# A change to a kernel

A Trainium2 kernel in Tile for eight cores. Each change is traced through the code before it is run; then its result is given, and at the end why.

## The inputs

From the reference program:

~~~python
kernel_name = 'mk_seq_preln_d1_jaxref_r8_f33dcc'
~~~

The reference program's inputs, by name, type and shape, before any split over the cores:

~~~text
L0_attn_X: bfloat16 [1, 2048, 256]
L0_attn_ln_g: bfloat16 [256]
L0_attn_ln_b: bfloat16 [256]
L0_attn_Wq: bfloat16 [256, 256]
L0_attn_bq: bfloat16 [256]
L0_attn_Wk: bfloat16 [256, 256]
L0_attn_bk: bfloat16 [256]
L0_attn_Wv: bfloat16 [256, 256]
L0_attn_bv: bfloat16 [256]
L0_attn_Wo: bfloat16 [256, 256]
L0_attn_bo: bfloat16 [256]
L0_ffn_SU_ug: bfloat16 [256]
L0_ffn_SU_dp: bfloat16 [1024]
L0_ffn_Wscale_ug: bfloat16 [2048]
L0_ffn_Wscale_dp: bfloat16 [256]
L0_ffn_W_up: bfloat16 [1024, 256]
L0_ffn_W_gate: bfloat16 [1024, 256]
L0_ffn_W_down: bfloat16 [256, 1024]
~~~

## The kernel

This version passes the check below.

~~~python
import itertools
import numpy as np
import ml_dtypes
import concourse.bass as bass
from concourse import mybir
dt = mybir.dt
AF = mybir.ActivationFunctionType
ALU = mybir.AluOpType
AX = mybir.AxisListType
BF, F32, I32 = dt.bfloat16, dt.float32, dt.int32
G = [list(range(8))]
NEG = -1.0e9
EPS = 1e-5
MARGIN = 280.0
KEYS = 64
LMAX = 1e30
def _had(n):
    h = np.array([[1.0]], np.float32)
    while h.shape[0] < n:
        h = np.block([[h, h], [h, -h]])
    return h
def _blk(a):
    return a.reshape(2, 128, 256).transpose(1, 0, 2).reshape(128, 512)
_CW = {}
NC0 = 128 * 3 + 2
def _consts():
    p = np.arange(128)
    tri = np.where(p[:, None] > p[None, :], NEG, 0.0)
    hm = np.zeros((128, 2), np.float32)
    for h in range(2):
        hm[32 * h:32 * h + 32, h] = 1.0
    half = np.concatenate([np.eye(128)[:, 64 * (r % 2):64 * (r % 2) + 64] for r in range(8)], 1)
    parts = [
        ("ident", np.eye(128)),
        ("tri", tri),
        ("maskq", np.concatenate([tri.T[:, 0:64]] * 2, 1)),
        ("hm", hm),
        ("maskf", tri.T),
        ("H", _blk(_had(256) / 16.0)),
        ("Hp", _had(128)),
        ("Hn", -_had(128)),
        ("half", half),
    ]
    off = 0
    for n, a in parts:
        _CW[n] = (off, off + a.shape[1])
        off += a.shape[1]
    return np.concatenate([a for _, a in parts], 1).astype(np.float32).astype(ml_dtypes.bfloat16)
def input_shard_spec():
    ax = ("core_a", "core_b", "hbm")
    return {
        "L0_attn_Wq": (None, ax),
        "L0_attn_Wk": (None, ax),
        "L0_attn_Wv": (None, ax),
        "L0_attn_bq": (ax,),
        "L0_attn_bk": (ax,),
        "L0_attn_bv": (ax,),
        "L0_ffn_W_up": (ax, None),
        "L0_ffn_W_gate": (ax, None),
        "L0_ffn_W_down": (ax, None),
        "L0_ffn_Wscale_dp": (ax,),
    }
def kernel(tc, ins, outs):
    nc = tc.nc
    V, A, T, P, SY = nc.vector, nc.scalar, nc.tensor, nc.gpsimd, nc.sync
    I = {k.split("_", 1)[1]: v for k, v in ins.items()}
    out = outs[0]
    cdram = nc.inline_tensor(_consts(), name="consts")
    ncw = cdram.shape[1] - 512
    eng = mybir.EngineType
    with (
        tc.tile_pool(name="sb", bufs=1) as sb,
        tc.tile_pool(name="wk", bufs=2) as wk,
        tc.tile_pool(name="pp", bufs=5) as pp,
        tc.tile_pool(name="psS", bufs=2, space=bass.MemoryType.PSUM) as psS,
        tc.tile_pool(name="psA", bufs=1, space=bass.MemoryType.PSUM) as psA,
        tc.tile_pool(name="psM", bufs=3, space=bass.MemoryType.PSUM) as psM,
    ):
        def m(shape, d, name):
            return psM.tile(shape, d, name=name, tag="m")
        def cc(n, a=None, b=None):
            o, e = _CW[n]
            return cst[:, o + (a or 0): (e if b is None else o + b)]
        def gather(dst, src):
            with tc.collective(replica_groups=G, shared_outs=[dst], sems=1) as cl:
                (r,) = cl.sems
                inc = cl.remote_dma_broadcast_einops(dst, src, remote_sem=r, repeat="R p f -> S p R f")
                cl.wait_inc(r, inc, acquire=[dst])
        xs = sb.tile([128, 2, 256], BF, name="xs")
        xr = I["attn_X"][0].rearrange("(c r j) d -> r c j d", c=4, r=8)
        cst = sb.tile([128, ncw], BF, name="cst")
        gb = sb.tile([128, 2, 2], BF, name="gb")
        wraw = sb.tile([128, 3, 2, 32], BF, name="wraw")
        braw = sb.tile([1, 3, 32], BF, name="braw")
        with tc.manual_schedule(engines={eng.SP, eng.Activation}):
            pid = SY.partition_id()
            for t in range(2):
                SY.dma_start(xs[:, t, :], xr[bass.ds(pid, 1), 2 * t:2 * t + 2].rearrange("r c j d -> (r c) j d"))
            A.dma_start(cst[:, 0:NC0], cdram[:, 0:NC0])
            A.dma_start(gb[:, 0, :], I["attn_ln_g"].rearrange("(k p) -> p k", p=128))
            A.dma_start(gb[:, 1, :], I["attn_ln_b"].rearrange("(k p) -> p k", p=128))
            for i, n in ((1, "k"), (0, "q")):
                A.dma_start(wraw[:, i], I[f"attn_W{n}"].rearrange("(k p) c -> p k c", p=128))
            wsu = sb.tile([128, 2, 1], BF, name="wsu")
            wn = sb.tile([128, 2, 256], BF, name="wn")
            wsd = sb.tile([32, 1], BF, name="wsd")
            wd = sb.tile([32, 1024], BF, name="wd")
            su = sb.tile([128, 2], BF, name="su")
            sd = sb.tile([128, 8], BF, name="sd")
            x4 = sb.tile([64, 4, 256], BF, name="x4")
            bob = sb.tile([64, 256], BF, name="bob")
            wo = sb.tile([128, 2, 256], BF, name="wo")
            wqk = sb.tile([128, 2, 2, 128], BF, name="wqk")
            brow = sb.tile([1, 2, 128], BF, name="brow")
            hs = sb.tile([128, 64], BF, name="hs")
            SY.dma_start(wsu[:], I["ffn_Wscale_ug"].rearrange("(g r p) -> p g r", g=2, r=8)[:, :, bass.ds(pid, 1)])
            SY.dma_start(wn[:, 0, :], I["ffn_W_up"][:, :])
            SY.dma_start(wn[:, 1, :], I["ffn_W_gate"][:, :])
            SY.dma_start(wsd[:], I["ffn_Wscale_dp"].rearrange("(p o) -> p o", o=1))
            SY.dma_start(wd[:], I["ffn_W_down"][:, :])
            for i, n in ((1, "k"), (0, "q"), (2, "v")):
                SY.dma_start(braw[:, i, :], I[f"attn_b{n}"].rearrange("(o c) -> o c", o=1))
            SY.dma_start(cst[:, NC0:ncw], cdram[:, NC0:ncw])
            SY.dma_start(wraw[:, 2], I["attn_Wv"].rearrange("(k p) c -> p k c", p=128))
            SY.dma_start(su[:], I["ffn_SU_ug"].rearrange("(k p) -> p k", p=128))
            SY.dma_start(sd[:], I["ffn_SU_dp"].rearrange("(k p) -> p k", p=128))
            SY.dma_start(bob[:], I["attn_bo"].rearrange("(o d) -> o d", o=1).to_broadcast([64, 256]))
            SY.dma_start(x4[:].unsqueeze(1), xr[bass.ds(pid, 1)].rearrange("r c j d -> j r c d"))
            SY.dma_start(hs[:].unsqueeze(1), cdram[:, ncw:ncw + 512].rearrange("p (r n) -> p r n", r=8)[:, bass.ds(pid, 1), :])
            SY.dma_start(wo[:], I["attn_Wo"].rearrange("(k p) d -> p k d", p=128))
        warm = sb.tile([128, 512], BF, name="warm")
        onesr = sb.tile([1, 128], BF, name="onesr")
        onec = sb.tile([128, 1], BF, name="onec")
        gbf = sb.tile([128, 2, 2], F32, name="gbf")
        bcol = sb.tile([128, 4], F32, name="bcol")
        hmf = sb.tile([128, 2], F32, name="hmf")
        bvb = sb.tile([128, 32], F32, name="bvb")
        nb = sb.tile([128, 2, 256], BF, name="nb")
        xnT = sb.tile([128, 2, 2, 2, 64], BF, name="xnT")
        xa = [sb.tile([128, 8, 2, 64], BF, name=f"xa{c}") for c in range(2)]
        xa23 = sb.tile([128, 8, 2, 2, 64], BF, name="xa23")
        mhalf = sb.tile([128, 1], F32, name="mhalf")
        qT = [sb.tile([128, 512], BF, name=f"qT{c}") for c in range(4)]
        kT = [sb.tile([128, 2, 512], BF, name=f"kT{c}") for c in range(4)]
        va = [sb.tile([128, 4, 2, 32], BF, name=f"va{c}") for c in range(4)]
        cm = [sb.tile([128, 4, 128], BF, name=f"cm{c}") for c in range(4)]
        kz = sb.tile([128, 2, KEYS], BF, name="kz")
        xb = sb.tile([64, 4, 256], F32, name="xb")
        flg = sb.tile([128, 4, 8], F32, name="flg")
        ans = [sb.tile([128, 8, 32], BF, name=f"an{c}") for c in range(4)]
        rcv = [sb.tile([128, 8, 32], BF, name=f"rcv{c}") for c in range(4)]
        flall = sb.tile([128, 8, 2], BF, name="flall")
        wall = sb.tile([128, 8, 768], BF, name="wall")
        oall = [sb.tile([64, 8, 256], BF, name=f"oall{c}") for c in range(4)]
        oal = sb.tile([64, 8, 2, 128], BF, name="oal")
        def tok(c, k):
            return xa[c][:, :, k, :] if c < 2 else xa23[:, :, c - 2, k, :]
        def clear(c):
            P.memset(va[c][:], 0.0)
            P.memset(va[c][:, :, :, 16:17], 1.0)
            P.memset(cm[c][:], 0.0)
        mvs = [sb.tile([128, 2], F32, name=f"mv{t}") for t in range(2)]
        rss = [sb.tile([128, 1], F32, name=f"rs{t}") for t in range(2)]
        def stats(t):
            st = wk.tile([128, 6], F32, name="st")
            V.bn_stats(st[:], xs[:, t, :])
            V.bn_aggr(mvs[t][:], st[:])
            ve = wk.tile([128, 1], F32, name="ve")
            V.tensor_scalar(ve[:], mvs[t][:, 1:2], 1.0 + EPS, EPS * EPS, ALU.mult, ALU.add)
            P.tensor_tensor(rss[t][:], ve[:], mhalf[:], ALU.pow)
        def own(t):
            V.tensor_scalar(nb[:, t, :], xs[:, t, :], mvs[t][:, 0:1], rss[t][:], ALU.subtract, ALU.mult)
            if t == 0:
                V.tensor_copy(gbf[:], gb[:])
            pt = m([128, 2, 2, 64], BF, "pt")
            for k in range(2):
                T.transpose(pt[:, k].rearrange("p c n -> p (c n)"), nb[:, t, 128 * k:128 * k + 128], cc("ident"))
            for k in range(2):
                V.tensor_scalar(xnT[:, t, :, k, :], pt[:, k], gbf[:, 0, k:k + 1], gbf[:, 1, k:k + 1], ALU.mult, ALU.add)
            if t == 0:
                with tc.collective(replica_groups=G, shared_outs=[xa[0][:], xa[1][:]], sems=2) as cl:
                    for c in range(2):
                        inc = cl.remote_dma_broadcast_einops(
                            xa[c][:].rearrange("p R k n -> p R (k n)"), xnT[:, 0, c].rearrange("p k n -> p (k n)"),
                            remote_sem=cl.sems[c], repeat="R p f -> S p R f")
                    for c in range(2):
                        cl.wait_inc(cl.sems[c], inc, acquire=[xa[c][:]])
            else:
                gather(xa23[:].rearrange("p R c k n -> p R (c k n)"), xnT[:, 1].rearrange("p c k n -> p (c k n)"))
        def biases():
            pb_ = m([128, 34], F32, "pbias")
            for i in range(2):
                T.matmul(pb_[:, i:i + 1], lhsT=brow[:, i, :], rhs=onesr[:, 0:1], start=True, stop=True)
            T.matmul(pb_[:, 2:34], lhsT=onesr[:], rhs=braw[:, 2, :], start=True, stop=True)
            V.tensor_copy(bcol[:, 0:1], pb_[:, 0:1])
            V.tensor_scalar(bcol[:, 2:4], hmf[:], pb_[:, 1:2], None, ALU.mult)
            V.tensor_copy(bvb[:], pb_[:, 2:34])
        def proj_k(c):
            pk = m([128, 512], F32, "pk")
            for k in range(2):
                T.matmul(pk[:], lhsT=wqk[:, 1, k, :], rhs=tok(c, k), start=k == 0, stop=k == 1)
            return pk
        def evac_k(c, pk, e=None):
            if c == 0:
                for h in range(2):
                    A.activation(kz[:, h], pk[:, 0:KEYS], AF.Identity, bias=bcol[:, 2 + h:3 + h], scale=hmf[:, h:h + 1])
            for h in range(2):
                if c == 0 or e is A:
                    A.activation(kT[c][:, h], pk[:], AF.Identity, bias=bcol[:, 2 + h:3 + h], scale=hmf[:, h:h + 1])
                else:
                    V.tensor_scalar(kT[c][:, h], pk[:], hmf[:, h:h + 1], bcol[:, 2 + h:3 + h], ALU.mult, ALU.add)
        def proj_q(c):
            pq = m([128, 512], F32, "pq")
            for k in range(2):
                T.matmul(pq[:], lhsT=wqk[:, 0, k, :], rhs=tok(c, k), start=k == 0, stop=k == 1)
            return pq
        def evac_q(c, pq):
            V.tensor_scalar(qT[c][:], pq[:], bcol[:, 0:1], None, ALU.add)
        def proj_max(c):
            mx = wk.tile([128, 4, 2], F32, name="mx")
            pm = m([128, 4, 2, KEYS], F32, "pm")
            for j in range(4):
                first = c == 0 and j == 0
                T.matmul(pm[:, j], lhsT=qT[c][:, 128 * j:128 * j + 128], rhs=kz[:], start=True, stop=not first)
                if first:
                    T.matmul(pm[:, j].rearrange("p h n -> p (h n)"), lhsT=cc("ident"), rhs=cc("maskq"), start=False, stop=True)
            V.tensor_reduce(mx[:], pm[:], axis=AX.X, op=ALU.max)
            set_shift(c, mx)
        def set_shift(c, mx):
            V.tensor_scalar(cm[c][:, :, 0:64].rearrange("p j (h r) -> p j h r", h=2)[:, :, :, 16], mx[:], -1.0, -MARGIN,
                            ALU.mult, ALU.add)
        def proj_shift(c):
            ps = m([128, 4, 128], F32, "ps")
            for j in range(4):
                T.matmul(ps[:, j, :], lhsT=cm[c][:, j, :], rhs=cc("ident"), start=True, stop=True)
            V.tensor_tensor(qT[c][:], ps[:].rearrange("p j n -> p (j n)"), qT[c][:], ALU.add)
        def project(c):
            for i, f in ((0, evac_q), (1, evac_k)):
                p = m([128, 512], F32, "pj")
                for k in range(2):
                    T.matmul(p[:], lhsT=wqk[:, i, k, :], rhs=tok(c, k), start=k == 0, stop=k == 1)
                    if k:
                        f(c, p)
                    yield
            proj_max(c)
            yield
            proj_shift(c)
            yield
            yield from values(c)
        def values(c):
            pv = m([128, 4, 32], F32, "pv")
            for j in range(4):
                for e in range(2):
                    po = pv[64 * e:64 * e + 64, j, :]
                    for k in range(2):
                        T.matmul(po, lhsT=tok(c, k)[:, 2 * j + e, :],
                                 rhs=wraw[:, 2, k, :], start=k == 0, stop=k == 1)
                if j == 1 and c > 1:
                    yield
            V.tensor_tensor(va[c][:, :, :, 0:16], pv[:].rearrange("p j (h r) -> p j h r", h=2),
                            bvb[:].rearrange("p (h r) -> p h r", h=2).unsqueeze(1).to_broadcast([128, 4, 2, 16]), ALU.add)
            yield
        accs, Ss, prs, done = {}, {}, {}, {}
        def span(c, kb):
            return max(0, 128 * (kb - 4 * c))
        def scores(c, kb):
            kc, kj, q0, diag = kb // 4, kb % 4, span(c, kb), kb == 15
            S = Ss[c, kb] = psS.tile([128, 2, 512], F32, name="S", tag="S")
            for h in range(2):
                T.matmul(S[:, h, q0:512], lhsT=kT[kc][:, h, 128 * kj:128 * kj + 128], rhs=qT[c][:, q0:512],
                         start=True, stop=not diag)
                if diag:
                    T.matmul(S[:, h, q0:q0 + 128], lhsT=cc("ident"), rhs=cc("tri"), start=False, stop=True)
        def exps(c, kb):
            q0 = span(c, kb)
            pr = prs[c, kb] = pp.tile([128, 2, 512], BF, name="pr")
            A.activation(pr[:, :, q0:512], Ss.pop((c, kb))[:, :, q0:512], AF.Exp, scale=0.25)
            if 4 * c <= kb < 15:
                P.affine_select(out=pr[:, :, q0:q0 + 128], in_=pr[:, :, q0:q0 + 128], pattern=[[0, 2], [1, 128]],
                                compare_op=ALU.is_ge, fill=zero, base=0, channel_multiplier=-1)
        def av(c, kb):
            kc, kj = kb // 4, kb % 4
            if kb == 0:
                accs[c] = psA.tile([128, 4, 2, 17], F32, name="acc", tag="acc")
                T.matmul(accs[c][:].rearrange("p j h r -> p (j h r)"), lhsT=warm[:, 0:128], rhs=warm[:, 0:136], start=True, stop=True)
            pr = prs.pop((c, kb))
            for j in range(max(0, kb - 4 * c), 4):
                for h in range(2):
                    T.matmul(accs[c][:, j, h, :], lhsT=pr[:, h, 128 * j:128 * j + 128], rhs=va[kc][:, kj, h, 0:17],
                             start=False, stop=True, skip_group_check=True)
            done[c] = done.get(c, 0) + 1
            if done[c] == 4 * c + 4:
                rl = wk.tile([128, 4, 2], F32, name="rl")
                V.reciprocal(rl[:], accs[c][:, :, :, 16])
                for e in range(2):
                    V.tensor_tensor(ans[c][:].rearrange("p (j e) (h r) -> p j e h r", e=2, h=2)[:, :, e], accs[c][:, :, :, 0:16],
                                    rl[:].unsqueeze(3).to_broadcast([128, 4, 2, 16]), ALU.mult)
                V.tensor_scalar(flg[:, c].rearrange("p (s h) -> p s h", h=2), accs[c][:, :, :, 16], LMAX, None, ALU.is_le)
                send(c)
        def send(c):
            with tc.collective(replica_groups=G, shared_outs=[rcv[c][:]], sems=1) as cl:
                (r,) = cl.sems
                inc = cl.remote_dma_broadcast_einops(rcv[c][:], ans[c][:], remote_sem=r, rearrange="R p S f -> S p R f")
                cl.wait_inc(r, inc, acquire=[rcv[c][:]])
        def share_flags():
            fl = wk.tile([128, 2], BF, name="fl")
            V.tensor_reduce(fl[:, 0:1], flg[:].rearrange("p c s -> p (c s)"), axis=AX.X, op=ALU.min)
            V.tensor_copy(fl[:, 1:2], fl[:, 0:1])
            gather(flall[:], fl[:])
        wsuf = sb.tile([128, 2, 1], F32, name="wsuf")
        suf = sb.tile([128, 2], F32, name="suf")
        wdf = sb.tile([32, 1], F32, name="wdf")
        wsc = sb.tile([128, 2, 256], BF, name="wsc")
        wds = sb.tile([32, 1024], BF, name="wds")
        wT = sb.tile([128, 2, 256], BF, name="wT")
        wdt = sb.tile([128, 8, 32], BF, name="wdt")
        mine = sb.tile([128, 768], BF, name="mine")
        def prep_scale():
            A.copy(wsuf[:], wsu[:])
            for g in range(2):
                A.activation(wsc[:, g, :], wn[:, g, :], AF.Copy, scale=wsuf[:, g, :])
            A.mul(wdf[:], wsd[:], 1.0 / 32)
            A.activation(wds[:], wd[:], AF.Copy, scale=wdf[:])
        def prep_up():
            pw = m([128, 2, 2, 128], BF, "pw")
            for k in range(2):
                for g in range(2):
                    T.transpose(pw[:, k, g, :], wsc[:, g, 128 * k:128 * k + 128], cc("ident"))
            V.tensor_copy(wT[:], pw[:].rearrange("p k g n -> p k (g n)"))
        def prep_down():
            pd = m([128, 8, 32], BF, "pd")
            for j in range(8):
                T.transpose(pd[:, j, :], wds[:, 128 * j:128 * j + 128], cc("ident")[0:32, 0:32])
            V.tensor_copy(wdt[:], pd[:])
        def prep_hup():
            ph1 = m([128, 2, 256], F32, "ph1")
            for k in range(2):
                for j in range(2):
                    T.matmul(ph1[:, k, :], lhsT=cc("H", 256 * j + 128 * k, 256 * j + 128 * k + 128), rhs=wT[:, j, :],
                             start=j == 0, stop=j == 1)
            for k in range(2):
                V.tensor_scalar(mine[:, 256 * k:256 * k + 256], ph1[:, k, :], suf[:, k:k + 1], None, ALU.mult)
        def prep_hdown(ph, lo, hi):
            h8 = _had(8)
            for i in range(lo, hi):
                for j in range(8):
                    T.matmul(ph[:, i, :], lhsT=cc("Hp" if h8[i, j] > 0 else "Hn"), rhs=wdt[:, j, :],
                             start=j == 0, stop=j == 7)
            if hi == 8:
                V.tensor_tensor(mine[:, 512:768].rearrange("p (i o) -> p i o", i=8), ph[:],
                                sd[:].unsqueeze(2).to_broadcast([128, 8, 32]), ALU.mult)
        def gate_up(dst, c0, lo, hi, u):
            for i in range(lo, hi):
                for k in range(2):
                    T.matmul(dst[:, i - lo, :], lhsT=wall[:, i, 256 * k + c0:256 * k + c0 + 128], rhs=u[:, k, :],
                             start=k == 0, stop=k == 1)
        def down(po, zs, lo, hi):
            for i in range(lo, hi):
                T.matmul(po[:], lhsT=zs[:, i - lo, :], rhs=wall[:, :, 512 + 32 * i:544 + 32 * i], start=i == 0, stop=i == 7)
        def tail(c, last):
            hot = heat if last else (lambda n: None)
            hot(6)
            pa = m([128, 2, 64], F32, "pa")
            for k in range(2):
                T.matmul(pa[:, k, :], lhsT=rcv[c][:, 4 * k:4 * k + 4, :].rearrange("p r f -> p (r f)"), rhs=hs[:],
                         start=True, stop=True)
            aT = wk.tile([128, 2, 64], BF, name="aT")
            V.tensor_copy(aT[:], pa[:])
            yield
            hot(1)
            px = m([64, 256], F32, "px")
            for k in range(2):
                T.matmul(px[:], lhsT=aT[:, k, :], rhs=wo[:, k, :], start=k == 0, stop=k == 1)
            x2 = wk.tile([64, 256], F32, name="x2")
            V.tensor_tensor(x2[:], px[:], xb[:, c, :], ALU.add)
            st = wk.tile([64, 6], F32, name="st2")
            V.bn_stats(st[:], x2[:])
            mv = wk.tile([64, 2], F32, name="mv2")
            V.bn_aggr(mv[:], st[:])
            rs = wk.tile([64, 1], F32, name="rs2")
            ve = wk.tile([64, 1], F32, name="ve2")
            V.tensor_scalar(ve[:], mv[:, 1:2], EPS, None, ALU.add)
            yield
            yield
            P.tensor_tensor(rs[:], ve[:], mhalf[0:64, :], ALU.pow)
            if last:
                share_flags()
            yield
            n = wk.tile([64, 256], BF, name="n")
            V.tensor_scalar(n[:], x2[:], mv[:, 0:1], rs[:], ALU.subtract, ALU.mult)
            yield
            hot(6)
            pn = m([128, 2, 64], BF, "pn")
            for k in range(2):
                T.transpose(pn[:, k, :], n[:, 128 * k:128 * k + 128], cc("ident")[0:64, 0:64])
            u = wk.tile([128, 2, 64], BF, name="u")
            V.tensor_copy(u[:], pn[:])
            yield
            if last:
                pgs = [psS.tile([128, 4, 64], F32, name=f"pgl{f}", tag="S") for f in range(2)]
                pus = [m([128, 4, 64], F32, f"pul{f}") for f in range(2)]
                sil = [wk.tile([128, 4, 64], BF, name=f"sil{f}") for f in range(2)]
                z = [wk.tile([128, 4, 64], BF, name=f"zl{f}") for f in range(2)]
                for f in range(2):
                    gate_up(pgs[f], 128, 4 * f, 4 * f + 4, u)
                    A.activation(sil[f][:], pgs[f][:], AF.Silu)
                for f in range(2):
                    gate_up(pus[f], 0, 4 * f, 4 * f + 4, u)
                hot(2)
                for f in range(2):
                    V.tensor_tensor(z[f][:], sil[f][:], pus[f][:], ALU.mult)
                osl = [wk.tile([64, 128], BF, name=f"osl{f}") for f in range(2)]
                pol = [psS.tile([64, 128], F32, name=f"pol{f}", tag="S") for f in range(2)]
                for f in range(2):
                    for i in range(8):
                        T.matmul(pol[f][:], lhsT=z[i // 4][:, i % 4, :], rhs=wall[:, 4 * f:4 * f + 4, 512 + 32 * i:544 + 32 * i],
                                 start=i == 0, stop=i == 7)
                    V.tensor_tensor(osl[f][:], pol[f][:], x2[:, 128 * f:128 * f + 128], ALU.add)
                with tc.collective(replica_groups=G, shared_outs=[oal[:]], sems=2) as cl:
                    for f in range(2):
                        inc = cl.remote_dma_broadcast_einops(oal[:, :, f, :], osl[f][:], remote_sem=cl.sems[f], repeat="R p f -> S p R f")
                    for f in range(2):
                        cl.wait_inc(cl.sems[f], inc, acquire=[oal[:, :, f, :]])
                SY.dma_start(out[0, 512 * c:512 * c + 512].rearrange("(r j) d -> j r d", r=8), oal[:].rearrange("p r f d -> p r (f d)"))
                return
            pg = m([128, 8, 64], F32, "pg")
            gate_up(pg[:, 0:4], 128, 0, 4, u)
            yield
            gate_up(pg[:, 4:8], 128, 4, 8, u)
            yield
            th = wk.tile([128, 8, 64], F32, name="th")
            A.activation(th[:], pg[:], AF.Tanh, scale=0.5)
            pup = m([128, 8, 64], F32, "pup")
            gate_up(pup[:, 0:4], 0, 0, 4, u)
            yield
            z1 = wk.tile([128, 8, 64], F32, name="z1")
            V.scalar_tensor_tensor(z1[:], th[:], 1.0, pg[:], ALU.add, ALU.mult)
            gate_up(pup[:, 4:8], 0, 4, 8, u)
            yield
            z = wk.tile([128, 8, 64], BF, name="z")
            V.scalar_tensor_tensor(z[:], z1[:], 0.5, pup[:], ALU.mult, ALU.mult)
            yield
            po = m([64, 256], F32, "po")
            for i in range(0, 8, 2):
                down(po, z[:, i:i + 2], i, i + 2)
                if i < 6:
                    yield
            os_ = wk.tile([64, 256], BF, name="os")
            V.tensor_tensor(os_[:], po[:], x2[:], ALU.add)
            yield
            yield
            gather(oall[c][:], os_[:])
            SY.dma_start(out[0, 512 * c:512 * c + 512].rearrange("(r j) d -> j r d", r=8), oall[c][:])
            yield
        def fallback():
            for c in range(4):
                evac_q(c, proj_q(c))
                part = wk.tile([128, 4, 2, 4], F32, name="part")
                V.memset(part[:], NEG)
                for j in range(4):
                    for b in range(c + 1):
                        w = 512 if b < c else 128 * (j + 1)
                        for h in range(2):
                            pm = m([128, 512], F32, "pmf")
                            T.matmul(pm[:, 0:w], lhsT=qT[c][:, 128 * j:128 * j + 128], rhs=kT[b][:, h, 0:w],
                                     start=True, stop=b < c)
                            if b == c:
                                T.matmul(pm[:, w - 128:w], lhsT=cc("ident"), rhs=cc("maskf"), start=False, stop=True)
                            V.tensor_reduce(part[:, j, h, b:b + 1], pm[:, 0:w], axis=AX.X, op=ALU.max)
                mx = wk.tile([128, 4, 2], F32, name="mx")
                V.tensor_reduce(mx[:], part[:], axis=AX.X, op=ALU.max)
                set_shift(c, mx)
                proj_shift(c)
            for c in range(4):
                done[c] = 0
                for kb in range(4 * c + 4):
                    scores(c, kb)
                    exps(c, kb)
                    av(c, kb)
                run(tail(c, False))
        def run(*gs):
            for _ in itertools.chain(*gs):
                pass
        def heat(n):
            w = psA.tile([128, 512], F32, name="heat", tag="acc")
            for _ in range(n):
                T.matmul(w[:], lhsT=warm[:, 0:128], rhs=warm[:], start=True, stop=True)
        zero = P.to_reg(0.0)
        with tc.manual_schedule(engines={eng.PE, eng.Activation, eng.DVE, eng.Pool}):
            V.memset(warm[:], 0.0)
            V.memset(wqk[:], 0.0)
            V.memset(brow[:], 0.0)
            V.memset(brow[:, 1, 0:64].rearrange("o (g r) -> o g r", r=32)[:, :, 16:17], 1.0)
            P.memset(mhalf[:], -0.5)
            P.memset(onesr[:], 1.0)
            P.memset(onec[:], 1.0)
            clear(0)
            heat(12)
            stats(0)
            stats(1)
            for i in (1, 0):
                A.copy(wqk[:, i, :, 0:64].rearrange("p k (h r) -> p k h r", h=2)[:, :, :, 0:16],
                       wraw[:, i].rearrange("p k (h r) -> p k h r", h=2))
            prep_scale()
            own(0)
            heat(2)
            V.tensor_copy(hmf[:], cc("hm"))
            own(1)
            prep_up()
            for i in (1, 0):
                V.tensor_copy(brow[:, i, 0:64].rearrange("o (h r) -> o h r", h=2)[:, :, 0:16],
                              braw[:, i, :].rearrange("o (h r) -> o h r", h=2))
            biases()
            P.tensor_copy(suf[:], su[:])
            clear(1)
            prep_down()
            q0 = proj_q(0)
            evac_q(0, q0)
            evac_k(0, proj_k(0))
            kq1 = psS.tile([128, 2, 512], F32, name="kq1", tag="S")
            for i in range(2):
                for k in range(2):
                    T.matmul(kq1[:, i, :], lhsT=wqk[:, 1 - i, k, :], rhs=tok(1, k), start=k == 0, stop=k == 1)
            evac_k(1, kq1[:, 0, :], A)
            proj_max(0)
            run(values(0))
            ph = m([128, 8, 32], F32, "ph")
            prep_hdown(ph, 0, 3)
            proj_shift(0)
            prep_hdown(ph, 3, 6)
            evac_q(1, kq1[:, 1, :])
            clear(2)
            clear(3)
            P.tensor_tensor(xb[:], x4[:], bob[:].unsqueeze(1).to_broadcast([64, 4, 256]), ALU.add)
            steps = [(c, kb) for c in range(4) for kb in range(4 * c + 4)]
            fill = {n: [] for n in range(len(steps))}
            def put(g, *at):
                for n in at:
                    fill[n].append(g)
            def spread(g, n, lo, hi):
                put(g, *[lo + (hi - lo) * i // n for i in range(n)])
            def each(f, *a):
                f(*a)
                yield
            put(each(proj_max, 1), 0)
            put(each(proj_shift, 1), 1)
            put(values(1), 2)
            put(each(prep_hdown, ph, 6, 8), 2)
            put(each(prep_hup), 3)
            put(each(gather, wall[:], mine[:]), 4)
            spread(project(2), 8, 3, 11)
            spread(tail(0, False), 17, 9, 25)
            spread(project(3), 8, 11, 21)
            spread(tail(1, False), 17, 18, 32)
            spread(tail(2, False), 16, 29, 40)
            scores(*steps[0])
            late = []
            for n, (c, kb) in enumerate(steps):
                if n + 1 < len(steps):
                    scores(*steps[n + 1])
                exps(c, kb)
                for q in [q for q in late if n - q >= (2 if steps[q][1] >= 4 * steps[q][0] or steps[q][1] == 0 else 1)]:
                    av(*steps[q])
                    late.remove(q)
                late.append(n)
                for g in fill[n]:
                    next(g, None)
            for q in late:
                av(*steps[q])
            run(*[g for n in fill for g in fill[n]], tail(3, True))
            f1 = wk.tile([128, 1], BF, name="f1")
            V.tensor_reduce(f1[:], flall[:, :, 0], axis=AX.X, op=ALU.min)
            pfl = m([1, 1], F32, "pfl")
            T.matmul(pfl[:], lhsT=f1[:], rhs=onec[:], start=True, stop=True)
            fi = wk.tile([1, 1], I32, name="fi")
            V.tensor_scalar(fi[:], pfl[:], 127.5, None, ALU.is_lt)
        bad = nc.values_load(fi[0:1, 0:1], min_val=0, max_val=1)
        with tc.If(bad > 0):
            fallback()
~~~

## The check

Each version is built for the chip and then run in the instruction-level simulator with its race detector on. The run must end, and the outputs must be finite and agree with the reference within bounds. A version can fail by a data race, a semaphore race, a deadlock, NaN or inf, wrong values, a read of memory that it has not written, or a refusal by the build. The simulator fills memory that was never written with NaN and refuses most reads of bytes that still belong to an earlier tile. Tile gives a tile its slot at its first write; tiles of one tag take their slots in the order in which the code first writes them, while other ready work may be reordered; a deadlock over slots is found when the kernel is built. The race detector takes semaphore waits and drains, with what follows from them, as order. Queue order serves between TensorE's matmuls and transposes, except in the row-tile case below; on another engine it does not order a compute instruction's write after an earlier compute instruction's read, whatever the distance. It also counts as data races, when nothing orders them, two engines on one PSUM bank and 32-partition quadrant, reads included; two matmuls from different row tiles of one tiling mode into one bank and quadrant; and two Pool instructions in which different Q7 cores both read or both write the same 16 partitions, the cores being counted from each operand's start partition. A wait on an engine's compute instruction covers its earlier compute instructions. Most reads of SBUF or PSUM bytes last written under another tensor's name are refused, padding included.

## Change 1, to the kernel above

~~~diff
--- before.py
+++ after.py
@@ -13,6 +13,7 @@
 EPS = 1e-5
 MARGIN = 280.0
 KEYS = 64
+PACE = 220
 LMAX = 1e30
 def _had(n):
     h = np.array([[1.0]], np.float32)
@@ -107,8 +108,8 @@
             wd = sb.tile([32, 1024], BF, name="wd")
             su = sb.tile([128, 2], BF, name="su")
             sd = sb.tile([128, 8], BF, name="sd")
-            x4 = sb.tile([64, 4, 256], BF, name="x4")
-            bob = sb.tile([64, 256], BF, name="bob")
+            x4 = sb.tile([64, 2, 256], BF, name="x4")
+            bob = sb.tile([128, 256], BF, name="bob")
             wo = sb.tile([128, 2, 256], BF, name="wo")
             wqk = sb.tile([128, 2, 2, 128], BF, name="wqk")
             brow = sb.tile([1, 2, 128], BF, name="brow")
@@ -124,8 +125,8 @@
             SY.dma_start(wraw[:, 2], I["attn_Wv"].rearrange("(k p) c -> p k c", p=128))
             SY.dma_start(su[:], I["ffn_SU_ug"].rearrange("(k p) -> p k", p=128))
             SY.dma_start(sd[:], I["ffn_SU_dp"].rearrange("(k p) -> p k", p=128))
-            SY.dma_start(bob[:], I["attn_bo"].rearrange("(o d) -> o d", o=1).to_broadcast([64, 256]))
-            SY.dma_start(x4[:].unsqueeze(1), xr[bass.ds(pid, 1)].rearrange("r c j d -> j r c d"))
+            SY.dma_start(bob[:], I["attn_bo"].rearrange("(o d) -> o d", o=1).to_broadcast([128, 256]))
+            SY.dma_start(x4[:].unsqueeze(1), xr[bass.ds(pid, 1), 2:4].rearrange("r c j d -> j r c d"))
             SY.dma_start(hs[:].unsqueeze(1), cdram[:, ncw:ncw + 512].rearrange("p (r n) -> p r n", r=8)[:, bass.ds(pid, 1), :])
             SY.dma_start(wo[:], I["attn_Wo"].rearrange("(k p) d -> p k d", p=128))
         warm = sb.tile([128, 512], BF, name="warm")
@@ -145,13 +146,14 @@
         va = [sb.tile([128, 4, 2, 32], BF, name=f"va{c}") for c in range(4)]
         cm = [sb.tile([128, 4, 128], BF, name=f"cm{c}") for c in range(4)]
         kz = sb.tile([128, 2, KEYS], BF, name="kz")
-        xb = sb.tile([64, 4, 256], F32, name="xb")
+        xb01 = sb.tile([128, 256], F32, name="xb01")
+        xb = sb.tile([64, 2, 256], F32, name="xb")
         flg = sb.tile([128, 4, 8], F32, name="flg")
         ans = [sb.tile([128, 8, 32], BF, name=f"an{c}") for c in range(4)]
         rcv = [sb.tile([128, 8, 32], BF, name=f"rcv{c}") for c in range(4)]
         flall = sb.tile([128, 8, 2], BF, name="flall")
         wall = sb.tile([128, 8, 768], BF, name="wall")
-        oall = [sb.tile([64, 8, 256], BF, name=f"oall{c}") for c in range(4)]
+        oall = {c: sb.tile([128 if c == 0 else 64, 8, 256], BF, name=f"oall{c}") for c in (0, 2, 3)}
         oal = sb.tile([64, 8, 2, 128], BF, name="oal")
         def tok(c, k):
             return xa[c][:, :, k, :] if c < 2 else xa23[:, :, c - 2, k, :]
@@ -238,28 +240,27 @@
             for i, f in ((0, evac_q), (1, evac_k)):
                 p = m([128, 512], F32, "pj")
                 for k in range(2):
+                    yield 262, 0
                     T.matmul(p[:], lhsT=wqk[:, i, k, :], rhs=tok(c, k), start=k == 0, stop=k == 1)
                     if k:
                         f(c, p)
-                    yield
+            yield 270, 0
             proj_max(c)
-            yield
+            yield 270, 2
             proj_shift(c)
-            yield
             yield from values(c)
         def values(c):
             pv = m([128, 4, 32], F32, "pv")
             for j in range(4):
+                if j % 2 == 0:
+                    yield 210, 0
                 for e in range(2):
                     po = pv[64 * e:64 * e + 64, j, :]
                     for k in range(2):
                         T.matmul(po, lhsT=tok(c, k)[:, 2 * j + e, :],
                                  rhs=wraw[:, 2, k, :], start=k == 0, stop=k == 1)
-                if j == 1 and c > 1:
-                    yield
             V.tensor_tensor(va[c][:, :, :, 0:16], pv[:].rearrange("p j (h r) -> p j h r", h=2),
                             bvb[:].rearrange("p (h r) -> p h r", h=2).unsqueeze(1).to_broadcast([128, 4, 2, 16]), ALU.add)
-            yield
         accs, Ss, prs, done = {}, {}, {}, {}
         def span(c, kb):
             return max(0, 128 * (kb - 4 * c))
@@ -357,50 +358,53 @@
         def down(po, zs, lo, hi):
             for i in range(lo, hi):
                 T.matmul(po[:], lhsT=zs[:, i - lo, :], rhs=wall[:, :, 512 + 32 * i:544 + 32 * i], start=i == 0, stop=i == 7)
-        def tail(c, last):
+        def tail(cs, last):
+            nt, c = 64 * len(cs), cs[0]
             hot = heat if last else (lambda n: None)
+            res = xb01[:] if c == 0 else xb[:, c - 2, :]
+            yield 70 * len(cs), 0
             hot(6)
-            pa = m([128, 2, 64], F32, "pa")
-            for k in range(2):
-                T.matmul(pa[:, k, :], lhsT=rcv[c][:, 4 * k:4 * k + 4, :].rearrange("p r f -> p (r f)"), rhs=hs[:],
-                         start=True, stop=True)
-            aT = wk.tile([128, 2, 64], BF, name="aT")
+            pa = m([128, 2, nt], F32, "pa")
+            for k in range(2):
+                for e, ce in enumerate(cs):
+                    T.matmul(pa[:, k, 64 * e:64 * e + 64], lhsT=rcv[ce][:, 4 * k:4 * k + 4, :].rearrange("p r f -> p (r f)"),
+                             rhs=hs[:], start=True, stop=True)
+            aT = wk.tile([128, 2, nt], BF, name="aT")
             V.tensor_copy(aT[:], pa[:])
-            yield
+            yield 262, 1
             hot(1)
-            px = m([64, 256], F32, "px")
+            px = m([nt, 256], F32, "px")
             for k in range(2):
                 T.matmul(px[:], lhsT=aT[:, k, :], rhs=wo[:, k, :], start=k == 0, stop=k == 1)
-            x2 = wk.tile([64, 256], F32, name="x2")
-            V.tensor_tensor(x2[:], px[:], xb[:, c, :], ALU.add)
-            st = wk.tile([64, 6], F32, name="st2")
+            x2 = wk.tile([nt, 256], F32, name="x2")
+            V.tensor_tensor(x2[:], px[:], res, ALU.add)
+            st = wk.tile([nt, 6], F32, name="st2")
             V.bn_stats(st[:], x2[:])
-            mv = wk.tile([64, 2], F32, name="mv2")
+            mv = wk.tile([nt, 2], F32, name="mv2")
             V.bn_aggr(mv[:], st[:])
-            rs = wk.tile([64, 1], F32, name="rs2")
-            ve = wk.tile([64, 1], F32, name="ve2")
+            rs = wk.tile([nt, 1], F32, name="rs2")
+            ve = wk.tile([nt, 1], F32, name="ve2")
             V.tensor_scalar(ve[:], mv[:, 1:2], EPS, None, ALU.add)
-            yield
-            yield
-            P.tensor_tensor(rs[:], ve[:], mhalf[0:64, :], ALU.pow)
+            yield 0, 2
+            P.tensor_tensor(rs[:], ve[:], mhalf[0:nt, :], ALU.pow)
             if last:
                 share_flags()
-            yield
-            n = wk.tile([64, 256], BF, name="n")
+            yield 0, 1
+            n = wk.tile([nt, 256], BF, name="n")
             V.tensor_scalar(n[:], x2[:], mv[:, 0:1], rs[:], ALU.subtract, ALU.mult)
-            yield
+            yield 70 * len(cs), 1
             hot(6)
-            pn = m([128, 2, 64], BF, "pn")
-            for k in range(2):
-                T.transpose(pn[:, k, :], n[:, 128 * k:128 * k + 128], cc("ident")[0:64, 0:64])
-            u = wk.tile([128, 2, 64], BF, name="u")
+            pn = m([128, 2, nt], BF, "pn")
+            for k in range(2):
+                T.transpose(pn[:, k, :], n[:, 128 * k:128 * k + 128], cc("ident")[0:nt, 0:nt])
+            u = wk.tile([128, 2, nt], BF, name="u")
             V.tensor_copy(u[:], pn[:])
-            yield
             if last:
                 pgs = [psS.tile([128, 4, 64], F32, name=f"pgl{f}", tag="S") for f in range(2)]
                 pus = [m([128, 4, 64], F32, f"pul{f}") for f in range(2)]
                 sil = [wk.tile([128, 4, 64], BF, name=f"sil{f}") for f in range(2)]
                 z = [wk.tile([128, 4, 64], BF, name=f"zl{f}") for f in range(2)]
+                yield 0, 0
                 for f in range(2):
                     gate_up(pgs[f], 128, 4 * f, 4 * f + 4, u)
                     A.activation(sil[f][:], pgs[f][:], AF.Silu)
@@ -423,35 +427,37 @@
                         cl.wait_inc(cl.sems[f], inc, acquire=[oal[:, :, f, :]])
                 SY.dma_start(out[0, 512 * c:512 * c + 512].rearrange("(r j) d -> j r d", r=8), oal[:].rearrange("p r f d -> p r (f d)"))
                 return
-            pg = m([128, 8, 64], F32, "pg")
-            gate_up(pg[:, 0:4], 128, 0, 4, u)
-            yield
-            gate_up(pg[:, 4:8], 128, 4, 8, u)
-            yield
-            th = wk.tile([128, 8, 64], F32, name="th")
-            A.activation(th[:], pg[:], AF.Tanh, scale=0.5)
-            pup = m([128, 8, 64], F32, "pup")
-            gate_up(pup[:, 0:4], 0, 0, 4, u)
-            yield
-            z1 = wk.tile([128, 8, 64], F32, name="z1")
-            V.scalar_tensor_tensor(z1[:], th[:], 1.0, pg[:], ALU.add, ALU.mult)
-            gate_up(pup[:, 4:8], 0, 4, 8, u)
-            yield
-            z = wk.tile([128, 8, 64], BF, name="z")
-            V.scalar_tensor_tensor(z[:], z1[:], 0.5, pup[:], ALU.mult, ALU.mult)
-            yield
-            po = m([64, 256], F32, "po")
+            z = wk.tile([128, 8, nt], BF, name="z")
+            R = len(cs)
+            w = 8 // R
+            for r in range(R):
+                i0 = w * r
+                pg = m([128, w, nt], F32, "pg")
+                yield 270, 1 - r
+                gate_up(pg[:, 0:w // 2], 128, i0, i0 + w // 2, u)
+                yield 270, 0
+                gate_up(pg[:, w // 2:w], 128, i0 + w // 2, i0 + w, u)
+                yield 270, 1
+                th = wk.tile([128, w, nt], F32, name="th")
+                A.activation(th[:], pg[:], AF.Tanh, scale=0.5)
+                pup = m([128, w, nt], F32, "pup")
+                gate_up(pup[:, 0:w // 2], 0, i0, i0 + w // 2, u)
+                yield 270, 0
+                z1 = wk.tile([128, w, nt], F32, name="z1")
+                V.scalar_tensor_tensor(z1[:], th[:], 1.0, pg[:], ALU.add, ALU.mult)
+                gate_up(pup[:, w // 2:w], 0, i0 + w // 2, i0 + w, u)
+                yield 0, 1
+                V.scalar_tensor_tensor(z[:, i0:i0 + w, :], z1[:], 0.5, pup[:], ALU.mult, ALU.mult)
+            po = m([nt, 256], F32, "po")
             for i in range(0, 8, 2):
+                yield 262, int(i == 0)
                 down(po, z[:, i:i + 2], i, i + 2)
-                if i < 6:
-                    yield
-            os_ = wk.tile([64, 256], BF, name="os")
+            os_ = wk.tile([nt, 256], BF, name="os")
             V.tensor_tensor(os_[:], po[:], x2[:], ALU.add)
-            yield
-            yield
+            yield 0, 1
             gather(oall[c][:], os_[:])
-            SY.dma_start(out[0, 512 * c:512 * c + 512].rearrange("(r j) d -> j r d", r=8), oall[c][:])
-            yield
+            for e, ce in enumerate(cs):
+                SY.dma_start(out[0, 512 * ce:512 * ce + 512].rearrange("(r j) d -> j r d", r=8), oall[c][64 * e:64 * e + 64])
         def fallback():
             for c in range(4):
                 evac_q(c, proj_q(c))
@@ -477,7 +483,8 @@
                     scores(c, kb)
                     exps(c, kb)
                     av(c, kb)
-                run(tail(c, False))
+                if c:
+                    run(tail([0, 1] if c == 1 else [c], False))
         def run(*gs):
             for _ in itertools.chain(*gs):
                 pass
@@ -531,30 +538,28 @@
             evac_q(1, kq1[:, 1, :])
             clear(2)
             clear(3)
-            P.tensor_tensor(xb[:], x4[:], bob[:].unsqueeze(1).to_broadcast([64, 4, 256]), ALU.add)
+            P.tensor_tensor(xb01[:], xs[:, 0, :], bob[:], ALU.add)
+            P.tensor_tensor(xb[:], x4[:], bob[0:64].unsqueeze(1).to_broadcast([64, 2, 256]), ALU.add)
             steps = [(c, kb) for c in range(4) for kb in range(4 * c + 4)]
-            fill = {n: [] for n in range(len(steps))}
-            def put(g, *at):
-                for n in at:
-                    fill[n].append(g)
-            def spread(g, n, lo, hi):
-                put(g, *[lo + (hi - lo) * i // n for i in range(n)])
-            def each(f, *a):
+            def unit(f, cost, *a):
+                yield cost, 0
                 f(*a)
-                yield
-            put(each(proj_max, 1), 0)
-            put(each(proj_shift, 1), 1)
-            put(values(1), 2)
-            put(each(prep_hdown, ph, 6, 8), 2)
-            put(each(prep_hup), 3)
-            put(each(gather, wall[:], mine[:]), 4)
-            spread(project(2), 8, 3, 11)
-            spread(tail(0, False), 17, 9, 25)
-            spread(project(3), 8, 11, 21)
-            spread(tail(1, False), 17, 18, 32)
-            spread(tail(2, False), 16, 29, 40)
+            chains = [
+                [0, 2, unit(proj_max, 270, 1)],
+                [1, 2, unit(proj_shift, 270, 1)],
+                [2, 3, values(1)],
+                [2, 5, unit(prep_hdown, 400, ph, 6, 8)],
+                [3, 6, unit(prep_hup, 530)],
+                [7, 7, unit(gather, 0, wall[:], mine[:])],
+                [3, 10, project(2)],
+                [11, 22, project(3)],
+                [16, 33, tail([0, 1], False)],
+                [28, 40, tail([2], False)],
+            ]
+            nxt = {id(g): next(g[2]) for g in chains}
             scores(*steps[0])
             late = []
+            room = 0
             for n, (c, kb) in enumerate(steps):
                 if n + 1 < len(steps):
                     scores(*steps[n + 1])
@@ -563,11 +568,21 @@
                     av(*steps[q])
                     late.remove(q)
                 late.append(n)
-                for g in fill[n]:
-                    next(g, None)
+                room = min(room, 0) + 0.35 * (512 - span(c, kb)) + PACE
+                for g in chains:
+                    while nxt[id(g)] is not None and n >= g[0]:
+                        cost, gap = nxt[id(g)]
+                        if gap:
+                            g[0] = max(g[0], n + gap) if g[0] <= n else g[0]
+                            nxt[id(g)] = (cost, 0)
+                            continue
+                        if cost and room < cost / 2 and n < g[1]:
+                            break
+                        room -= cost
+                        nxt[id(g)] = next(g[2], None)
             for q in late:
                 av(*steps[q])
-            run(*[g for n in fill for g in fill[n]], tail(3, True))
+            run(*[g[2] for g in chains], tail([3], True))
             f1 = wk.tile([128, 1], BF, name="f1")
             V.tensor_reduce(f1[:], flall[:, :, 0], axis=AX.X, op=ALU.min)
             pfl = m([1, 1], F32, "pfl")
~~~

### Trace

1. Diff, hunk by hunk.
- `PACE = 220`: a host-side budget.
- `x4` shrinks to two chunks; `bob` grows to 128 partitions; both DMAs follow.
- `xb01` [128,256] is added; `xb` holds chunks 2 and 3; `oall` becomes a dict with a 128-partition entry 0.
- `project` and `values` now yield (cost, gap) before each piece of work.
- `tail(cs, last)` handles chunks 0 and 1 as 128 rows; PSUM tag `m` tiles take `nt` columns or rows; gate/up runs in R rounds.
- `fallback` calls the merged tail.
- The Pool add of `xb` splits in two.
- Fixed fill positions become `chains` of [start, deadline, generator], driven by `room`.

2. Residual. Does `xb01` match the merged rows? `xs[:, 0, :]` was loaded from `xr[pid, 0:2]` in order (c, j), so partition 64e+j is chunk e, row j. `pa[:, k, 64*e:64*e+64]` puts chunk e in the same rows of `px`. `xb[:, c - 2, :]` is used for c = 2 and 3, and `x4` was loaded from `2:4`. `bob` is written by its broadcast DMA on 128 partitions. Closed by those indices.

3. Merged shapes. `pa` [128,2,128] F32 is 1 KiB; each of its matmuls is a single start/stop group, so clearing bits over the bank leaves the other columns' data intact, as the Trainium skill's PSUM page states. `pg` is [128,4,128] F32 = 2 KiB, exactly a bank. `px` and `po` are 1 KiB. `cc("ident")[0:128, 0:128]` is the whole identity. `z[:, i:i + 2]` gives [128,2,128], so `zs[:, i - lo, :]` is a legal stationary operand. The output DMAs take partitions 64e to 64e+63 of `oall[0]`. All legal.

4. Slots of tag `m` (three). Early: `ph` lives from set-up until its last piece; `values(1)` holds `pv` between steps 2 and 3; `project(2)` begins at 3 or later. `proj_max`, `proj_shift` and `prep_hup` finish their tiles inside one unit. That makes at most three. Later, `project(3)` holds one and the merged tail holds `pg` and `pup`: three. For `tail([2])`, gaps from step 28 put pa at 28, px 29, pow 31, n 32, pn 33, first `pg` 34; the merged tail's r loop is past by then if its budget of about 3750 is met from step 16 at roughly 390 a step. No four-way overlap appears.

5. `wall`. `prep_hdown` must end by 5, `prep_hup` by 6, the gather runs at 7. All writes of `mine` are emitted first. Closed by the deadlines, since these units have gap 0.

6. Do the deadlines also hold for `project`, whose yield before the shift is `yield 270, 2`? The first consumer is `scores(2, 0)`, steps[12], issued at the top of loop n = 11 by `scores(*steps[n + 1])`. So `proj_shift(2)` must be emitted by n = 10, the chain's deadline. The room is run by hand with `room = min(room, 0) + 0.35 * (512 - span(c, kb)) + PACE`.
- n=0: 399.2; `proj_max(1)` 270 leaves 129.2.
- n=1: span 128, 354.4; `proj_shift(1)` leaves 84.4.
- n=2: span 256, 309.6; `values(1)` 210 leaves 99.6; next 210 needs 105, break.
- n=3: span 384, 264.8; `values(1)` runs, 54.8. hdown, hup and project break.
- n=4: 399.2; hdown 400 leaves -0.8.
- n=5: 398.4; hup 530 leaves -131.6.
- n=6: 267.6; project(2) q k=0 leaves 5.6.
- n=7: 399.2; gather; q k=1 with `evac_q` leaves 137.2; k k=0 (needs 131) leaves -124.8.
- n=8: span 0, 274.4; k k=1 with `evac_k` leaves 12.4; `proj_max` needs 135, break.
- n=9: span 128, 354.4; `proj_max(2)` runs, 84.4. The next yield is (270, 2).

7. What happens with that gap at n=9? `g[0]` is 3, so `g[0] = max(g[0], n + gap)` sets 11, and `while ... n >= g[0]` ends. At n=10 the condition 10 >= 11 is false, so nothing runs: the deadline `g[1]` is tested only inside the loop, and does not override `g[0]`. At n=11 `scores(2, 0)` is emitted first; only afterwards, in the chain loop, does `proj_shift(2)` run.

8. Does Tile repair this? Dependencies follow the code's order: `scores(2, 0)` reads `qT[2]` as `evac_q` left it, and the shift's write of `qT[2]` becomes a write after that read. No race arises; the scores are simply unshifted. `values(2)` is also late, but `va[2]` is first used by key block 8 at step 20, so that does no harm.

9. Effect. `set_shift` writes `-max - MARGIN` into `cm`, which lands in the `qT` row that meets the ones row of `kT`. Before the shift that row is zero. For chunk 2, key block 0 is therefore exponentiated without the term, while blocks 1 to 11 carry exp(0.25·(−max−280)), at least a factor e^70 smaller for a non-negative max. Numerator and denominator are both dominated by the first 128 keys, so attention ignores the others. Finite wrong numbers follow for chunk 2.

10. Does the fallback rescue it? `flg` tests only `accs[...][16] <= LMAX` with 1e30. An unshifted sum over 128 keys stays below that unless scores/4 reach about 64 or more, so with moderate scores the flag stays good. With very large scores exp could overflow instead; the input scale is left out of the printed lines.

11. `project(3)`: step 11 leaves room near -425; q k=0 falls at 13, two pieces at 14, k k=1 at 15, `proj_max` at 16, shift at 18, before `scores(3, 0)` at n=23. No fault there. `tail([0, 1])` starts at 16, after `send(1)` at 13; `tail([2])` at 28, after `send(2)` at 25.

12. Weighing: the late `proj_shift(2)` is certain, because the order is fixed at build time. It involves no missing order, slot cycle or unwritten memory. The forecast is that the outputs for the third chunk are finite and wrong, with overflow a smaller possibility if the scores are large.

Verdict before the run: it gives wrong values (chance of passing: 5 in 100).

### Result

The version produced NaN or inf.

~~~text
concourse.bass_interp.WorkerFailure: Worker process crashed during simulation: 1 (exit code 1), 3 (exit code 1), 4 (exit code 1), 5 (exit code 1), 7 (exit code 1), 8 (exit code 1)
Worker 1 raised bass_rust.NonfiniteError: dt.float32@S_642_set:[[1024, 128], [1, 1024]]_acted has 2 nonfinite elements, 0.00152587890625%
(The other workers' errors are in this exception's `raised`, and on stderr.)
~~~

## Trying a fix

Steps 6, 7 and 10 found it: scores(2, 0) precedes proj_shift(2), whose gap outruns deadline 10. The 2 nonfinite values in the acted [128, 1024] S tile are likely its unshifted exponentials. The repair must cap every gap at g[1], which covers project(3) too.

~~~diff
--- before.py
+++ after.py
@@ -574,5 +574,5 @@
                         cost, gap = nxt[id(g)]
                         if gap:
-                            g[0] = max(g[0], n + gap) if g[0] <= n else g[0]
+                            g[0] = max(g[0], min(n + gap, g[1]))
                             nxt[id(g)] = (cost, 0)
                             continue
~~~

At n=9 the gap now gives g[0] = 10, and at n=10 the deadline forces proj_shift(2) and values(2) before scores(2, 0). The merged tail drops two gaps at 33 at most, which Tile's dependencies allow. Room falls to -380.4 at n=10, yet project(3) still shifts at 17, and tag m never needs over three slots. A second fault hidden in the merged tail is the remaining, smaller risk. Chance of passing: 88 in 100.

The patched version passed the check.

The run confirms that the capped gap clears the error; the patched version was not run on a chip. It cures the fault: `proj_shift(2)` precedes `scores(2, 0)`. "must cap every gap at g[1]" is too strong, since `yield 270, 1` in `project` would also serve. The patch gives up one step of waiting before that shift, and at n = 33 the merged tail's wait before its gather. The deadline does not force the shift: at n = 10 the room of 309.6 admits `proj_shift(2)`, and only the two pieces of `values(2)` need the deadline. That S held (2, 0) follows by elimination: it is the only score tile written before its shift, it is read over all 1024 columns as the message shows, and the patched version passes.

## Why change 1 failed

The rule is fp32 range together with code order: `AF.Exp` with `scale=0.25` overflows above about 88.7, a raw score near 355, and Tile keeps conflicting accesses, here those to `qT[2]`, in the order written. Before the change `spread(project(2), 8, 3, 11)` put the shift at 8, ahead of the first scores of chunk 2.

An overflowed row sum exceeds `LMAX`, so its `ALU.is_le` flag is 0, `bad` is 1, and `fallback()` recomputes every chunk after a fresh `proj_shift(c)`. That path was not run; the simulator stopped earlier. On a chip these inputs would be recomputed by the fallback, so only the checker objects.

The trace in hindsight. Steps 6 to 8 hold, and step 11's counts hold for the failing version; in the patched version `project(3)` shifts at 17 instead of 18. Step 9 went wrong: "Finite wrong numbers follow for chunk 2" assumed moderate raw scores, and step 12's forecast rested on it. Step 10 named overflow but set it aside. The printed code leaned the other way: `MARGIN = 280.0`, the subtracted key maximum and an `LMAX` of 1e30 exist because raw exponents may be large.

Step 4 dated `tail([2])` by gaps alone. In the failing version the merged tail leaves `room` at 129.2 at n = 29, below the 131 that `px` needs, so `px` falls at 30; in the patched version it falls at 32. The conclusion of at most three live `m` tiles holds in both.

Step 10 also missed a consequence: finite wrong outputs need every row sum, on every core, at or below `LMAX`. Any greater sum reaches `tc.If(bad > 0)` and is recomputed, so for large scores the lasting symptom is the nonfinite intermediate, not wrong final values.

To carry over. When a host-side scheduler delays a softmax shift, check that its gap cannot outlast its deadline before the first scores; if it can, weigh overflow of the unshifted exponent first, and follow the overflow flag to its fallback.
